# A change to a kernel

A Trainium2 kernel in raw Bass. Each change is traced through the code before it is run; then its result is given, and at the end why.

## The inputs

From the reference program:

~~~python
kernel_name = 'mk_macaron_d2_jaxref_r4_62ea2a'
~~~

The reference program's inputs, by name, type and shape:

~~~text
L0_attn_x: float32 [2, 2048, 256]
L0_attn_Wq: float32 [256, 256]
L0_attn_Wk: float32 [256, 256]
L0_attn_Wv: float32 [256, 256]
L0_attn_Wo: float32 [256, 256]
L0_ffn_gate_w: float32 [2, 256]
L0_ffn_w1: float32 [2, 256, 1024]
L0_ffn_b1: float32 [2, 1024]
L0_ffn_w2: float32 [2, 1024, 256]
L0_ffn_b2: float32 [2, 256]
L0_ffn_sw1: float32 [256, 1024]
L0_ffn_sb1: float32 [1024]
L0_ffn_sw2: float32 [1024, 256]
L0_ffn_sb2: float32 [256]
L1_attn_W_qkv: float32 [256, 256]
L1_attn_W_o: float32 [256, 256]
L1_ffn_w_gate: float32 [704, 256]
L1_ffn_w_up: float32 [704, 256]
L1_ffn_w_down: float32 [256, 704]
~~~

## The kernel

This version passes the check below. Parts that the changes do not touch are left out, as marked.

~~~python
from contextlib import ExitStack
import concourse.bass as bass
from concourse import mybir
F32 = mybir.dt.float32
F32R = mybir.dt.float32r
BF16 = mybir.dt.bfloat16
I32 = mybir.dt.int32
ALU = mybir.AluOpType
ACT = mybir.ActivationFunctionType
AX = mybir.AxisListType
P = 128
LN_EPS = 1e-5
CLIP = 1e-6
QB = 16
FP4_MAX = 6.0
SCALE_FLOOR = 1e-12
class Lanes:
    def __init__(self, nc, ctx):
        self.nc = nc
        self.names = ("tensor", "vector", "scalar", "gpsimd", "sync")
        self.sem = {n: ctx.enter_context(nc.semaphore(f"{n}_done")) for n in self.names}
        self.value = {}
        self.met = {n: {} for n in self.names}
        self.queue = {n: [] for n in self.names}
    def bump(self, sem, by):
        key = id(sem)
        self.value[key] = self.value.get(key, 0) + by
        return sem, self.value[key]
    def waits(self, lane, after):
        need = {}
        for token in after:
            if token is None:
                continue
            sem, value = token
            if value > need.get(id(sem), (sem, 0))[1]:
                need[id(sem)] = (sem, value)
        out = []
        for key, (sem, value) in need.items():
            if self.met[lane].get(key, 0) < value:
                self.met[lane][key] = value
                out.append((sem, value))
        return out
    def do(self, lane, make, after=(), signal=True):
        waits = self.waits(lane, after)
        token = self.bump(self.sem[lane], 1) if signal else None
        self.queue[lane].append((waits, make, self.sem[lane] if signal else None, 1))
        return token
    def pe(self, make, after=(), signal=False):
        return self.do("tensor", make, after, signal)
    def dve(self, make, after=()):
        return self.do("vector", make, after)
    def act(self, make, after=()):
        return self.do("scalar", make, after)
    def pool(self, make, after=()):
        return self.do("gpsimd", make, after)
    def dma(self, sem, out, in_, after=(), lane="sync"):
        waits = self.waits(lane, after)
# ... lines 58 to 60 left out
    def run(self):
        queue, self.queue = self.queue, {n: [] for n in self.names}
        def emit(engine, items):
            for waits, make, sem, by in items:
# ... lines 65 to 67 left out
                if sem is not None:
# ... lines 69 to 75 left out
class Slots:
    def __init__(self, buffers):
        self.buffers = list(buffers)
        self.readers = [[] for _ in self.buffers]
        self.turn = 0
    def take(self):
        i = self.turn % len(self.buffers)
        self.turn += 1
        free, self.readers[i] = self.readers[i], []
        return self.buffers[i], free, self.readers[i]
def build_program(nc, A):
    x_in = A["L0_attn_x"]
    nb, L, D = x_in.shape
    T = nb * L // P
    TB = L // P
    KD = D // P
# ... lines 92 to 94 left out
    H1 = A["L1_ffn_w_gate"].shape[0]
    C1 = (H1 + P - 1) // P
    R1 = H1 - (C1 - 1) * P
    NH = 16
    DH = D // NH
    GT = 4
    G = T // GT
    GW = GT * P
    HPP = P // DH
    assert D == KD * P and KD == 2 and DH == 16 and L % GW == 0 and NE == 3
    with ExitStack() as ctx:
        ln = Lanes(nc, ctx)
        def sb(name, shape, dt=F32, scope=ctx):
            return scope.enter_context(nc.sbuf_tensor(name, shape, dt))
# ... lines 109 to 111 left out
        x = sb("x", [P, T, D])
        stats = sb("stats", [P, T, 6])
        mv = sb("mv", [P, T, 2])
        std = sb("std", [P, T])
        rstd = sb("rstd", [P, T])
        eps = sb("eps", [P, 1])
        ident = sb("ident", [P, P])
        wgT = sb("wgT", [P, KD, H1])
        wuT = sb("wuT", [P, KD, H1])
        wdT = sb("wdT", [P, C1, D])
# ... lines 122 to 126 left out
        x_ready = [None] * T
        stats_ready = [None] * T
        def tile_stats(t, after):
            a = ln.dve(lambda e: e.bn_stats(stats[:, t, :], x[:, t, :]), after)
            stats_ready[t] = ln.dve(lambda e: e.bn_aggr(mv[:, t, :], stats[:, t, :]), [a])
        def inverse_std(t0, n):
            a = ln.act(lambda e: e.activation(std[:, t0:t0 + n], mv[:, t0:t0 + n, 1], ACT.Sqrt, bias=eps[:, 0:1]),
                       [eps_ready] + stats_ready[t0:t0 + n])
            return ln.dve(lambda e: e.reciprocal(rstd[:, t0:t0 + n], std[:, t0:t0 + n]), [a])
        def normalise(t, out, after):
            return ln.dve(lambda e: e.tensor_scalar(out, x[:, t, :], mv[:, t, 0:1], rstd[:, t:t + 1],
                                                    ALU.subtract, ALU.mult), after)
        eps_ready = ln.dve(lambda e: e.memset(eps[:], LN_EPS))
        z = ln.pool(lambda e: e.memset(ident[:], 0.0))
        ident_ready = ln.pool(lambda e: e.affine_select(out=ident[:], in_=ident[:], compare_op=ALU.not_equal,
                                                        fill=1.0, base=0, pattern=[[-1, P]],
                                                        channel_multiplier=1), [z])
        xin = x_in.rearrange("b (t p) d -> p (b t) d", p=P)
        for g in range(G):
            s = sem(f"x_in{g}")
            tok = ln.dma(s, x[:, g * GT:(g + 1) * GT, :], xin[:, g * GT:(g + 1) * GT, :])
            for t in range(g * GT, (g + 1) * GT):
                x_ready[t] = tok
        INV_MAX = 1.0 / FP4_MAX
# ... lines 151 to 157 stand in the diff
            def blocks(ap):
                return ap.rearrange("p (k j) -> p k j", j=QB)
            def spread(ap):
# ... lines 161 to 173 stand in the diff
        def turn_attention_weights(names, outs, raws, PS):
            for name, out, (raw, free, raw_readers) in zip(names, outs, (raws.take() for _ in names)):
                got = ln.dma(sem(f"w_{name}"), raw[:], A[name].rearrange("(o p) i -> p o i", p=P), free)
                yield
                ps, free, readers = PS.take()
                psk = ps.rearrange("p (k n) -> p k n", k=KD)
                for o in range(KD):
                    for k in range(KD):
                        m = ln.pe(lambda e, o=o, k=k, psk=psk, raw=raw: e.transpose(
                            psk[:, k, o * P:(o + 1) * P], raw[:, o, k * P:(k + 1) * P], ident[:]),
                            [got, ident_ready] + free, signal=(o == k == KD - 1))
                raw_readers.append(m)
                c = ln.act(lambda e, out=out, psk=psk: e.activation(out, psk, ACT.Copy), [m])
                readers.append(c)
                weights_turned.append(c)
                yield
        weights_turned = []
        def quantise_swiglu_weights(scope, PS):
            tmp = {"b": sb("qw_b", [P, 3, H1 // QB], scope=scope), "y": sb("qw_y", [P, 3, H1], scope=scope)}
            gu = sb("gu_raw", [P, 2, C1, D], scope=scope)
            guq = Slots([sb(f"gu_q{i}", [P, D], scope=scope) for i in range(2)])
            dn = sb("dn_raw", [P, KD, H1], scope=scope)
            dnq = sb("dn_q", [P, H1], scope=scope)
            full = (C1 - 1) * P
            got = {}
            for m, name in enumerate(("L1_ffn_w_gate", "L1_ffn_w_up")):
                s = sem(f"w_{name}")
                ln.dma(s, gu[:, m, 0:C1 - 1, :], A[name][0:full, :].rearrange("(c p) i -> p c i", p=P))
                got[m] = ln.dma(s, gu[0:R1, m, C1 - 1, :], A[name][full:H1, :])
            got_down = ln.dma(sem("w_down"), dn[:], A["L1_ffn_w_down"].rearrange("(o p) i -> p o i", p=P))
            tmp_free = []
            def chunk(m, out, c):
                n = P if c < C1 - 1 else R1
                gq, gfree, greaders = guq.take()
                q = quantise(gu[0:n, m, c, :], D, n, tmp, gq[0:n], [got[m]] + gfree, list(tmp_free))
                tmp_free[:] = [q]
                yield
                ps, free, readers = PS.take()
                for k in range(KD):
                    tr = ln.pe(lambda e, k=k: e.transpose(ps[:, k * P:k * P + n], gq[0:n, k * P:(k + 1) * P],
                                                          ident[0:n, 0:n]), [q] + free, signal=(k == KD - 1))
                greaders.append(tr)
# ... lines 216 to 218 left out
                yield
            def down_half(o, q):
                for c in range(C1):
                    n = P if c < C1 - 1 else R1
                    ps, free, readers = PS.take()
                    tr = ln.pe(lambda e, n=n, c=c, ps=ps: e.transpose(ps[0:n, 0:P], dnq[:, c * P:c * P + n],
                                                                      ident[:]), [q] + free, signal=True)
                    readers.append(ln.act(lambda e, n=n, c=c, ps=ps: e.activation(
                        wdT[0:n, c, o * P:(o + 1) * P], ps[0:n, 0:P], ACT.Copy), [tr]))
                    yield
                dnq_free[:] = [tr]
            dnq_free = []
            for m, out in ((0, wgT), (1, wuT)):
                for c in range(C1):
                    yield from chunk(m, out, c)
            for o in range(KD):
                q = quantise(dn[:, o, :], H1, P, tmp, dnq[:], [got_down] + dnq_free, list(tmp_free))
                tmp_free[:] = [q]
                yield
                yield from down_half(o, q)
        def ffn0(tag):
            with ExitStack() as scope:
                w1 = [sb(f"w1{p}_{tag}", [P, NE, KD, H0], F32R, scope) for p in ("hi", "lo")]
                w2 = [sb(f"w2{p}_{tag}", [P, NE, C0, D], F32R, scope) for p in ("hi", "lo")]
                b1 = sb(f"b1_{tag}", [P, NE * C0], scope=scope)
                b2h = sb(f"b2h_{tag}", [P, D], scope=scope)
                gate_w = [sb(f"gate_{p}_{tag}", [P, KD, P], F32R, scope) for p in ("hi", "lo")]
                gcol = sb(f"gate_cols_{tag}", [P, KD, NE - 1], scope=scope)
                gdiff = sb(f"gate_diff_{tag}", [P, KD], scope=scope)
                XN = Slots([sb(f"xn{tag}{i}", [P, D], scope=scope) for i in range(2)])
                XT = Slots([[sb(f"xT{p}{tag}{i}", [P, KD, GW], F32R, scope) for p in ("hi", "lo")]
                            for i in range(2)])
                MK = Slots([sb(f"mask{tag}", [P, NE - 1, GW], scope=scope)])
                HB = Slots([sb(f"hid{tag}{i}", [P, GW], scope=scope) for i in range(2)])
                HS = Slots([[sb(f"hid{p}{tag}{i}", [P, GW], F32R, scope) for p in ("hi", "lo")] for i in range(3)])
                RAW = Slots([sb(f"raw{tag}{i}", [P, GW], scope=scope) for i in range(2)])
                HP = Slots([psum[:, i, :] for i in range(3)])
                TP = Slots([psum[:, 3, :]])
                OP = Slots([psum[:, 4:6, :], psum[:, 6:8, :]])
                s_raw = [sem(f"w_raw{tag}{i}") for i in range(2)]
                def staged(rows, n, src):
                    raw, free, readers = RAW.take()
# ... lines 261 to 277 left out
                raw, free, readers = RAW.take()
# ... lines 279 to 299 left out
                def split_weights(ex):
                    a1 = (A["L0_ffn_sw1"] if ex == 0 else A["L0_ffn_w1"][ex - 1]).rearrange("(k p) h -> p k h", p=P)
                    a2 = (A["L0_ffn_sw2"] if ex == 0 else A["L0_ffn_w2"][ex - 1]).rearrange("(c p) d -> p c d", p=P)
# ... lines 303 to 310 left out
                def one_split(src, dst, ready, key):
                    raw, free, readers = RAW.take()
# ... lines 313 to 356 left out
                def gate(g):
# ... lines 358 to 367 left out
                def product(ps, pairs, after):
                    n = len(pairs)
                    for k, ((ahi, alo), (bhi, blo)) in enumerate(pairs):
                        for j, (a, b) in enumerate(((ahi, bhi), (ahi, blo), (alo, bhi))):
                            last[0] = ln.pe(lambda e, a=a, b=b, k=k, j=j: e.matmul(
                                ps, a, b, start=(k == j == 0), stop=(k == n - 1 and j == 2)), after,
                                signal=(k == n - 1 and j == 2))
# ... lines 375 to 385 left out
                def group(g, late, split):
                    s = state[g]
                    xt = s["xt"]
                    ops, ofree, oreaders = OP.take()
                    pending = []
                    ahead = iter(())
# ... lines 392 to 394 left out
                    def down(ex, c, hs, ready, hreaders):
                        first, final = (ex, c) == (0, 0), (ex, c) == (NE - 1, C0 - 1)
                        hi, lo = hs
                        for i in range(GT):
                            for j, (a, b) in enumerate(((hi, 0), (hi, 1), (lo, 0))):
                                m = ln.pe(lambda e, i=i, j=j, a=a, b=b: e.matmul(
                                    ops[:, i // 2, (i % 2) * D:(i % 2 + 1) * D], a[:, i * P:(i + 1) * P],
                                    w2[b][:, ex, c, :], start=(first and i % 2 == 0 and j == 0),
                                    stop=(final and j == 2), skip_group_check=True),
                                    [ready, w2_ready[ex, c // 2]] + (ofree if first else []),
                                    signal=(i == GT - 1 and j == 2))
                        hreaders.append(m)
                        return m
                    def up(ex, c):
# ... lines 409 to 413 left out
                        hid, hfree, hreaders = HB.take()
# ... lines 415 to 434 left out
                    for ex in range(NE):
                        for c in range(C0):
# ... lines 437 to 441 left out
                            if g + 1 < G and step == 2 * C0:
                                ahead = prepare(g + 1)
# ... lines 444 to 463 left out
                late = lambda: None
                for g in range(G):
                    late = group(g, late, rest)
                late()
                ln.run()
        def attn0():
            with ExitStack() as scope:
# ... lines 471 to 483 left out
                def ring(name, shape, n):
                    return Slots([sb(f"{name}{i}", shape, scope=scope) for i in range(n)])
                XN, XT = ring("axn", [P, D], 2), ring("axT", [P, D], 2)
# ... lines 487 to 490 left out
                ST, DN = ring("ast", [P, KD, HPP, VW], 2), ring("adn", [P, 2, NH], 2)
                OS = ring("aos", [P, 4 * P], 2)
                AO, AOT = ring("aao", [P, D], 2), ring("aaoT", [P, D], 2)
# ... lines 494 to 505 left out
                PO = Slots([psum[:, 6, :]])
# ... lines 507 to 521 left out
                def s1_turn(t, f):
                    ps, pfree, preaders = MISC.take()
                    xn = f["xn"]
# ... lines 525 to 532 left out
                def s2_project(t, f):
                    xt = f["xt"]
# ... lines 535 to 561 left out
                def s3_heads(t, f):
                    qk = f["qk"]
                    pt, ptfree, ptreaders = PQT.take()
                    for j in range(2 * KD):
                        m = ln.pe(lambda e, j=j: e.transpose(pt[:, j * P:(j + 1) * P], qk[:, j * P:(j + 1) * P],
                                                             ident[:]), [f["qk_ok"]] + ptfree,
                                  signal=(j == 2 * KD - 1))
# ... lines 569 to 619 left out
                def s5_product(t, f):
                    qt, st, at, v = f["qt"], f["st"], f["at"], f["v"]
                    po, pofree, poreaders = PO.take()
# ... lines 623 to 630 left out
                    for h in range(NH):
                        r0 = h % 4 * VW
                        m = ln.pe(lambda e, h=h, r0=r0: e.matmul(
                            po[r0:r0 + VW, h // 4 * P:(h // 4 + 1) * P], v[:, h * V1:h * V1 + VW], at[:, h, :],
                            start=False, stop=(h // 4 == NH // 4 - 1), skip_group_check=True,
                            tile_position=(0, r0)), [f["at_ok"], vzero], signal=(h == NH - 1))
# ... lines 637 to 639 left out
                    f["os_ok"] = ln.act(lambda e: e.activation(os[:], po, ACT.Copy), [m] + osfree)
                    f["os"] = os
                    poreaders.append(f["os_ok"])
                def s6_divide(t, f):
                    os = f["os"]
                    pt, ptfree, ptreaders = PQT.take()
                    for q in range(NH // 4):
                        m = ln.pe(lambda e, q=q: e.transpose(pt[:, q * P:(q + 1) * P], os[:, q * P:(q + 1) * P],
                                                             ident[:]), [f["os_ok"]] + ptfree,
                                  signal=(q == NH // 4 - 1))
                    f["os_r"].append(m)
                    def divide():
# ... lines 652 to 655 left out
                        b = ln.dve(lambda e: e.reciprocal(dn[:, 1, :], dn[:, 0, :]), [b])
                        ao, aofree, f["ao_r"] = AO.take()
                        b = ln.dve(lambda e: e.tensor_tensor(
                            ao[:].rearrange("p (h e) -> p h e", h=NH), pov[:, :, 0:DH],
                            dn[:, 1, :].unsqueeze(2).to_broadcast([P, NH, DH]), ALU.mult), [b] + aofree)
# ... lines 661 to 664 left out
                def s7_turn(t, f):
                    ao = f["ao"]
                    ps, pfree, preaders = MISC.take()
                    for k in range(KD):
                        m = ln.pe(lambda e, k=k: e.transpose(ps[:, k * P:(k + 1) * P], ao[:, k * P:(k + 1) * P],
                                                             ident[:]), [f["ao_ok"]] + pfree, signal=(k == KD - 1))
# ... lines 671 to 675 left out
                def s8_output(t, f):
                    aot = f["aot"]
                    pv, vfree, vreaders = PV.take()
                    for k in range(KD):
                        m = ln.pe(lambda e, k=k: e.matmul(pv[:, 0:D], aot[:, k * P:(k + 1) * P], wo0T[:, k, :],
                                                          start=(k == 0), stop=(k == KD - 1)),
                                  [f["aot_ok"]] + vfree, signal=(k == KD - 1))
                    f["aot_r"].append(m)
                    def residual():
                        u = ln.dve(lambda e: e.tensor_tensor(x[:, t, :], pv[:, 0:D], x[:, t, :], ALU.add), [m])
                        vreaders.append(u)
                        x_ready[t] = u
                        tile_stats(t, [u])
                    return residual
                def at(n, stage):
                    return stage(n, C[n]) if 0 <= n < T else None
                weights = later()
                at(0, s5_before)
                for n in range(T + 8):
                    residual = at(n - 8, s8_output)
                    at(n - 5, s5_product)
                    at(n - 3, s3_heads)
                    if residual:
                        residual()
# ... lines 700 to 702 left out
                    scores = at(n - 4, s4_scores) or iter(())
                    next(scores, None)
                    next(scores, None)
                    at(n - 1, s1_turn)
                    divide = at(n - 6, s6_divide)
                    if n > 8:
                        next(weights, None)
                    elu = at(n - 2, s2_project)
                    if divide:
                        divide()
                    if n > 4:
                        at(n - 4, s5_before)
                    if n > 7:
                        next(weights, None)
                    for _ in scores:
                        pass
                    if elu:
                        elu()
                for _ in weights:
                    pass
# ... lines 723 to 740 stand in the diff
                PH = Slots([psum[:, 5:7, :]])
# ... lines 742 to 759 stand in the diff
                                                             ident[:]), [q] + pfree, signal=(k == KD - 1))
                    qreaders.append(m)
# ... lines 762 to 796 stand in the diff
                        n = P if c < C1 - 1 else R1
                        m = ln.pe(lambda e, c=c, n=n: e.transpose(phf[0:n, c * P:(c + 1) * P],
                                                                  hq[:, c * P:c * P + n], ident[:]),
                                  [q] + pfree, signal=(c == C1 - 1))
                    hqreaders.append(m)
                    ht, tfree, treaders = HT.take()
                    ln.act(lambda e: e.activation(ht[:, 0:C1 - 1, :],
                                                  phf[:, 0:(C1 - 1) * P].rearrange("p (c n) -> p c n", n=P),
# ... lines 805 to 810 stand in the diff
                        m = ln.pe(lambda e, c=c, n=n: e.matmul(po[:, 0:D], ht[0:n, c, :], wdT[0:n, c, :],
# ... lines 812 to 817 stand in the diff
                    x_ready[t] = u
                    if store:
# ... lines 820 to 835 stand in the diff
        def attn1():
            with ExitStack() as scope:
                NP = 6
                KR = NP * DH
                KM = KR + 3
                HG = 4
                NG = NH // HG
                IC = L // GW
                VW = 32
                KEY = [0, 0, 1, 0, 1, 2]
                QRY = [0, 1, 0, 2, 1, 0]
                XN = Slots([sb(f"sxn{i}", [P, D], scope=scope) for i in range(2)])
                XT = Slots([sb("sxT", [P, KD, GW], scope=scope)])
                PART = Slots([sb(f"spart{i}", [P, 3, GW], BF16, scope=scope) for i in range(2)])
                REST = Slots([sb(f"srest{i}", [P, GW], scope=scope) for i in range(2)])
                V1 = DH + 1
                VB = Slots([sb(f"sv{i}", [P, TB, NH * V1 + VW - V1], scope=scope) for i in range(2)])
                KS = Slots([sb(f"sks{i}", [P, HG, L], BF16, scope=scope) for i in range(2)])
                QS = Slots([sb(f"sqs{i}", [P, HG, L], BF16, scope=scope) for i in range(2)])
                PR = Slots([sb(f"spr{i}", [P, 2, GW], scope=scope) for i in range(3)])
                OT = Slots([sb("sot", [P, GW], scope=scope)])
                NR = HG * GT
                MX = Slots([sb(f"smx{i}", [P, NR], scope=scope) for i in range(2)])
                MXP = Slots([sb(f"smxp{i}", [P, NR, IC], scope=scope) for i in range(2)])
                MR = Slots([sb(f"smr{i}", [NR, P], scope=scope) for i in range(2)])
                MB = Slots([sb(f"smb{i}", [NR, 3, P], BF16, scope=scope) for i in range(2)])
                RD = Slots([sb(f"srd{i}", [P, GT, HG], scope=scope) for i in range(2)])
                AO = sb("sao", [P, TB, D], scope=scope)
                AOT = Slots([sb(f"saoT{i}", [P, D], scope=scope) for i in range(2)])
                parts = nc.dram_tensor("q_parts", [3, D, L * nb], BF16).ap()
                maxima = nc.dram_tensor("row_maxima", [nb * NG * IC, 3, NR, P], BF16).ap()
# ... lines 867 to 869 left out
                ST = Slots([psum[:, 0:2, :], psum[:, 2:4, :]])
                PM = Slots([psum[:, 4, :], psum[:, 5, :],psum[:, 7, :]])
                PO = Slots([psum[:, 6, :]])
                MISC = PM
                r = inverse_std(0, T)
# ... lines 875 to 882 left out
                def project(b, B):
# ... lines 884 to 887 left out
                    def turned(g, i, xt, tfree):
                        t = b * TB + g * GT + i
                        xn, xfree, xreaders = XN.take()
                        n = normalise(t, xn[:], [r, x_ready[t]] + xfree)
                        ps, pfree, preaders = MISC.take()
                        for k in range(KD):
                            m = ln.pe(lambda e, k=k: e.transpose(ps[:, k * P:(k + 1) * P], xn[:, k * P:(k + 1) * P],
                                                                 ident[:]), [n] + pfree, signal=(k == KD - 1))
                        xreaders.append(m)
                        c = ln.act(lambda e: e.activation(
                            xt[:, :, i * P:(i + 1) * P], ps[:, 0:D].rearrange("p (k n) -> p k n", k=KD), ACT.Copy),
# ... lines 899 to 901 left out
                    def query_parts(g, o, xt, c):
                        ps, pfree, preaders = MISC.take()
                        for k in range(KD):
                            m = ln.pe(lambda e, k=k: e.matmul(ps, wqkv1T[:, k, o * P:(o + 1) * P], xt[:, k, :],
                                                              start=(k == 0), stop=(k == KD - 1)),
                                      [c] + pfree, signal=(k == KD - 1))
# ... lines 908 to 921 left out
                    def values_of(g, i, xt):
                        ps, pfree, preaders = MISC.take()
                        for k in range(KD):
                            m = ln.pe(lambda e, k=k: e.matmul(ps[:, 0:D], xt[:, k, i * P:(i + 1) * P],
                                                              wqkv1T[:, k, :], start=(k == 0), stop=(k == KD - 1)),
                                      pfree, signal=(k == KD - 1))
# ... lines 928 to 932 left out
                    for g in range(IC):
                        xt, tfree, treaders = XT.take()
# ... lines 935 to 944 left out
                def stack(B, g):
                    b = B["b"]
                    ks, kfree, kreaders = KS.take()
                    qs, qfree, qreaders = QS.take()
                    s = s_stack[g % 2]
                    for dst, which, free in ((ks, KEY, kfree), (qs, QRY, qfree)):
                        for j, part in enumerate(which):
                            src = parts[part, g * HG * DH:(g + 1) * HG * DH, b * L:(b + 1) * L]
                            tok = ln.dma(s, dst[j * DH:(j + 1) * DH], src.rearrange("(h f) n -> f h n", f=DH),
                                         B["sent"][-KD:] + free)
                    return dict(ks=ks, qs=qs, ready=tok, readers=(kreaders, qreaders), g=g, B=B)
                def max_steps(S, ic, U):
                    ks, qs = S["ks"], S["qs"]
                    mxp, free, pr = MXP.take()
                    for h in range(HG):
                        for i in range(GT):
                            for jc in range(IC):
                                ps, pfree, preaders = PM.take()
                                q0 = (ic * GT + i) * P
                                m = ln.pe(lambda e, h=h, q0=q0, jc=jc, ps=ps: e.matmul(
                                    ps, qs[0:KR, h, q0:q0 + P], ks[0:KR, h, jc * GW:(jc + 1) * GW],
                                    start=True, stop=True), [S["ready"]] + pfree, signal=True)
                                a = ln.dve(lambda e, h=h, i=i, jc=jc, ps=ps: e.tensor_reduce(
                                    mxp[:, h * GT + i, jc:jc + 1], ps, AX.X, ALU.max), [m] + free)
                                preaders.append(a)
                                yield
                    mx, mfree, mreaders = MX.take()
                    a = ln.dve(lambda e: e.tensor_reduce(mx[:], mxp[:], AX.X, ALU.max, negate=True), [a] + mfree)
                    pr.append(a)
                    yield
                    ps, pfree, preaders = PM.take()
                    m = ln.pe(lambda e: e.transpose(ps[0:NR, 0:P], mx[:], ident[:]), [a] + pfree, signal=True)
                    mreaders.append(m)
                    mr, rfree, rreaders = MR.take()
                    mb, bfree, breaders = MB.take()
                    a = ln.dve(lambda e: e.tensor_copy(mb[:, 0, :], ps[0:NR, 0:P]), [m] + bfree)
                    a = ln.dve(lambda e: e.tensor_tensor(mr[:], ps[0:NR, 0:P], mb[:, 0, :], ALU.subtract),
                               [a] + rfree)
                    preaders.append(a)
                    a = ln.pool(lambda e: e.tensor_copy(mb[:, 1, :], mr[:]), [a])
                    a = ln.pool(lambda e: e.tensor_tensor(mb[:, 2, :], mr[:], mb[:, 1, :], ALU.subtract), [a])
                    rreaders.append(a)
                    there = ln.dma(s_max[U["n"] % 2], maxima[U["n"]].rearrange("j r n -> r j n"), mb[:], [a])
                    tok = ln.dma(s_max[U["n"] % 2], qs[KR:KM, :, ic * GW:(ic + 1) * GW],
                                 maxima[U["n"]].rearrange("j (h i) n -> j h (i n)", h=HG), [there])
                    breaders.append(tok)
                    U["max_ready"] = tok
                def attend(U, tail, fill):
                    S, ic = U["S"], U["ic"]
                    ks, qs, g, B = S["ks"], S["qs"], S["g"], S["B"]
                    v = B["v"]
                    po, ofree, oreaders = PO.take()
                    lagged = []
                    def scores(jt, hp):
                        st, sfree, sreaders = ST.take()
                        for i in range(2):
                            hq = 2 * hp + i
                            m = ln.pe(lambda e, i=i, hq=hq: e.matmul(
                                st[:, i, :], ks[0:KM, hq, jt * P:(jt + 1) * P],
                                qs[0:KM, hq, ic * GW:(ic + 1) * GW], start=True, stop=True),
                                [U["max_ready"], kone] + sfree, signal=(i == 1))
                        pr, pfree, prreaders = PR.take()
                        a = ln.act(lambda e: e.activation(pr[:], st, ACT.Exp, scale=float(DH) ** -0.5),
                                   [m] + pfree)
                        sreaders.append(a)
                        lagged.append((jt, hp, pr, a, prreaders))
                    def values(jt, hp, pr, ready, prreaders):
                        for i in range(2):
                            hq = 2 * hp + i
                            c0 = (g * HG + hq) * V1
                            m = ln.pe(lambda e, i=i, hq=hq, c0=c0: e.matmul(
                                po[32 * hq:32 * hq + VW, :], v[:, jt, c0:c0 + VW], pr[:, i, :],
                                start=(jt == 0), stop=(jt == TB - 1), tile_position=(0, 32 * hq)),
                                [ready, B["v_ready"]] + (ofree if jt == 0 else []), signal=(i == 1))
                        prreaders.append(m)
                        return m
                    for jt in range(TB):
                        for hp in range(HG // 2):
                            fill()
                            if len(lagged) > 2:
                                values(*lagged.pop(0))
                            fill()
# ... lines 1027 to 1029 left out
                    while lagged:
                        m = values(*lagged.pop(0))
                    ot, otfree, otreaders = OT.take()
                    c = ln.dve(lambda e: e.tensor_copy(ot[:], po), [m] + otfree)
                    oreaders.append(c)
                    for readers in (*S["readers"], B["v_readers"]):
                        readers.append(m)
                    def tail():
                        ps, pfree, preaders = MISC.take()
                        for i in range(GT):
                            m = ln.pe(lambda e, i=i: e.transpose(ps[:, i * P:(i + 1) * P], ot[:, i * P:(i + 1) * P],
                                                                 ident[:]), [c] + pfree, signal=(i == GT - 1))
                        otreaders.append(m)
                        rd, rfree, rreaders = RD.take()
                        w = ps.rearrange("p (t h e) -> p t h e", t=GT, h=HG)
                        a = ln.dve(lambda e: e.reciprocal(rd[:], w[:, :, :, DH]), [m] + rfree)
                        a = ln.dve(lambda e: e.tensor_tensor(
                            AO[:, ic * GT:(ic + 1) * GT, g * HG * DH:(g + 1) * HG * DH].rearrange(
                                "p t (h e) -> p t h e", h=HG), w[:, :, :, 0:DH],
                            rd[:].unsqueeze(3).to_broadcast([P, GT, HG, DH]), ALU.mult), [a] + ao_readers)
# ... lines 1050 to 1053 left out
                def output(b, B):
                    ao_readers.clear()
                    def tile_out(i, t):
                        ps, pfree, preaders = MISC.take()
                        for k in range(KD):
                            m = ln.pe(lambda e, k=k: e.transpose(ps[:, k * P:(k + 1) * P],
                                                                 AO[:, i, k * P:(k + 1) * P], ident[:]),
                                      [B["out"]] + pfree, signal=(k == KD - 1))
                        ao_readers.append(m)
                        aot, tfree, treaders = AOT.take()
                        c = ln.act(lambda e: e.activation(aot[:], ps[:, 0:D], ACT.Copy), [m] + tfree)
                        preaders.append(c)
                        yield
                        ps2, pfree, preaders = MISC.take()
                        for k in range(KD):
                            m = ln.pe(lambda e, k=k: e.matmul(ps2[:, 0:D], aot[:, k * P:(k + 1) * P], wo1T[:, k, :],
                                                              start=(k == 0), stop=(k == KD - 1)), [c] + pfree,
                                      signal=(k == KD - 1))
                        treaders.append(m)
                        u = ln.dve(lambda e: e.tensor_tensor(x[:, t, :], ps2[:, 0:D], x[:, t, :], ALU.add), [m])
                        preaders.append(u)
                        x_ready[t] = u
                        tile_stats(t, [u])
                        yield
                    for i in range(TB):
                        yield from tile_out(i, b * TB + i)
# ... lines 1080 to 1114 stand in the diff
                        old = tail
                        def tail(old=old, U=U):
                            old()
                            U["put"] = output(U["b"] - 1, batches[U["b"] - 1])
                        def fill(fill0=fill, U=U):
                            fill0()
                            if "put" in U:
                                next(U["put"], None)
# ... lines 1123 to 1129 stand in the diff
        out_dram = A["out"].rearrange("b (t p) d -> p (b t) d", p=P)
        s_out = sem("x_out")
        ready = {}
        def store(t, u):
            if t is None:
                last = (s_out, ln.value[id(s_out)])
                ln.queue["sync"].append((ln.waits("sync", [last]), lambda e: e.nop(), None, 0))
                return
            ready[t] = u
            if t % GT == GT - 1:
                g = t // GT
                ln.dma(s_out, out_dram[:, g * GT:(g + 1) * GT, :], x[:, g * GT:(g + 1) * GT, :], [u])
        with layer0:
            ffn0("a")
            attn0()
# ... lines 1145 to 1151 left out
def kernel(**inputs):
    import numpy as _np
    import concourse.bacc as _bacc
    from concourse import mybir as _mybir
    from concourse.bass_utils import run_bass_kernel_spmd as _run
    nc = _bacc.Bacc("TRN2", target_bir_lowering=False, num_devices=1)
    arrays, args = {}, {}
    for name in _INS:
        a = _np.ascontiguousarray(inputs[name])
        arrays[f"in_{name}_dram"] = a
        args[name] = nc.dram_tensor(f"in_{name}_dram", a.shape, _mybir.dt.from_np(a.dtype), kind="ExternalInput").ap()
    shape = inputs["L0_attn_x"].shape
    args["out"] = nc.dram_tensor("out_0_dram", shape, _mybir.dt.float32, kind="ExternalOutput").ap()
    build_program(nc, args)
    r = _run(nc, [arrays], core_ids=[0])
    return r.results[0]["out_0_dram"]
~~~

## The check

Each version is built for the chip and then run in the instruction-level simulator with its race detector on. The run must end, and the outputs must be finite and agree with the reference within bounds. A version can fail by a data race, a semaphore race, a deadlock, NaN or inf, wrong values, a read of memory that it has not written, or a refusal by the build. The simulator fills memory that was never written with NaN and refuses most reads of bytes that still belong to an earlier tile.

## Change 1, to the kernel above

~~~diff
--- before.py
+++ after.py
@@ -151,7 +151,14 @@
         BELOW = 1.0 - 2.0 ** -24
         EXPONENT = 0x7F800000
         MAGIC = 1.5 * 2.0 ** 22
-        def quantise(src, n, np_, tmp, out, after, free):
+        def quantise(*args):
+            steps = quantise_steps(*args)
+            while True:
+                try:
+                    next(steps)
+                except StopIteration as end:
+                    return end.value
+        def quantise_steps(src, n, np_, tmp, out, after, free):
             nbk = n // QB
             amax, s, rs = (tmp["b"][:np_, i, :nbk] for i in range(3))
             y, c, r = (tmp["y"][:np_, i, :n] for i in range(3))
@@ -161,13 +168,19 @@
                 return ap.unsqueeze(2).to_broadcast([np_, nbk, QB])
             a = ln.dve(lambda e: e.tensor_reduce(amax, blocks(src), AX.X, ALU.max, apply_absolute_value=True),
                        after + free)
+            yield
             a = ln.dve(lambda e: e.tensor_scalar(s, amax, INV_MAX, SCALE_FLOOR, ALU.mult, ALU.max), [a])
-            a2 = ln.dve(lambda e: e.reciprocal(rs, s), [a])
+            yield
+            a = ln.dve(lambda e: e.reciprocal(rs, s), [a])
+            yield
             a = ln.dve(lambda e: e.scalar_tensor_tensor(out=blocks(y), in0=blocks(src), scalar=BELOW,
-                                                        in1=spread(rs), op0=ALU.mult, op1=ALU.mult), [a2])
+                                                        in1=spread(rs), op0=ALU.mult, op1=ALU.mult), [a])
+            yield
             b = ln.dve(lambda e: e.tensor_scalar(c.bitcast(I32), y.bitcast(I32), EXPONENT, None,
                                                  ALU.bitwise_and), [a])
+            yield
             b = ln.dve(lambda e: e.tensor_scalar(c, c, 1.0, MAGIC, ALU.max, ALU.mult), [b])
+            yield
             b = ln.dve(lambda e: e.tensor_tensor(r, y, c, ALU.add), [b])
             b = ln.pool(lambda e: e.tensor_tensor(r, r, c, ALU.subtract), [b])
             return ln.pool(lambda e: e.tensor_tensor(blocks(out), blocks(r), spread(s), ALU.mult), [b])
@@ -723,18 +736,17 @@
                 ln.run()
         def ffn1(tag, store):
             with ExitStack() as scope:
-                N = 2
-                XN = Slots([sb(f"fxn{tag}{i}", [P, D], scope=scope) for i in range(N)])
-                XQ = Slots([sb(f"fxq{tag}{i}", [P, D], scope=scope) for i in range(N)])
-                XT = Slots([sb(f"fxT{tag}{i}", [P, D], scope=scope) for i in range(N)])
-                SG = Slots([sb(f"fsg{tag}{i}", [P, H1], scope=scope) for i in range(N)])
-                HB = Slots([sb(f"fh{tag}{i}", [P, H1], scope=scope) for i in range(N)])
-                HQ = Slots([sb(f"fhq{tag}{i}", [P, H1], scope=scope) for i in range(N)])
-                HT = Slots([sb(f"fhT{tag}{i}", [P, C1, P], scope=scope) for i in range(N)])
+                XN = Slots([sb(f"fxn{tag}{i}", [P, D], scope=scope) for i in range(2)])
+                XQ = Slots([sb(f"fxq{tag}{i}", [P, D], scope=scope) for i in range(4)])
+                XT = Slots([sb(f"fxT{tag}{i}", [P, D], scope=scope) for i in range(2)])
+                SG = Slots([sb(f"fsg{tag}{i}", [P, H1], scope=scope) for i in range(2)])
+                HB = Slots([sb(f"fh{tag}{i}", [P, H1], scope=scope) for i in range(2)])
+                HQ = Slots([sb(f"fhq{tag}{i}", [P, H1], scope=scope) for i in range(3)])
+                HT = Slots([sb(f"fhT{tag}{i}", [P, C1, P], scope=scope) for i in range(2)])
                 TMP = Slots([{"b": sb(f"fqb{tag}{i}", [P, 3, H1 // QB], scope=scope),
-                              "y": sb(f"fqy{tag}{i}", [P, 3, H1], scope=scope)} for i in range(N)])
+                              "y": sb(f"fqy{tag}{i}", [P, 3, H1], scope=scope)} for i in range(2)])
                 TMX = Slots([{"b": sb(f"fxb{tag}{i}", [P, 3, D // QB], scope=scope),
-                              "y": sb(f"fxy{tag}{i}", [P, 3, D], scope=scope)} for i in range(N)])
+                              "y": sb(f"fxy{tag}{i}", [P, 3, D], scope=scope)} for i in range(2)])
                 PG = Slots([psum[:, 0:2, :]])
                 PU = Slots([psum[:, 2:4, :]])
                 PX = Slots([psum[:, 4, :]])
@@ -742,18 +754,21 @@
                 PO = Slots([psum[:, 7, :]])
                 HW = H1 // 2
                 r = inverse_std(0, T)
-                st = {}
-                def quantised_input(t):
+                xq_of, xt_of, gate_of, h_of, hq_of, ht_of = ({} for _ in range(6))
+                def halves(ap):
+                    return ap.rearrange("p (j n) -> p j n", j=2)
+                def quantise_x(t):
                     xn, xfree, xreaders = XN.take()
                     n = normalise(t, xn[:], [r, x_ready[t]] + xfree)
+                    yield
                     tmp, tmfree, tmreaders = TMX.take()
                     xq, qfree, qreaders = XQ.take()
-                    q = quantise(xn[:], D, P, tmp, xq[:], [n] + qfree, tmfree)
+                    q = yield from quantise_steps(xn[:], D, P, tmp, xq[:], [n] + qfree, tmfree)
                     xreaders.append(q)
                     tmreaders.append(q)
-                    st[t] = (xq, q, qreaders)
-                def gate_up(t):
-                    xq, q, qreaders = st.pop(t)
+                    xq_of[t] = (xq, q, qreaders)
+                def turn_x(t):
+                    xq, q, qreaders = xq_of.pop(t)
                     ps, pfree, preaders = PX.take()
                     for k in range(KD):
                         m = ln.pe(lambda e, k=k: e.transpose(ps[:, k * P:(k + 1) * P], xq[:, k * P:(k + 1) * P],
@@ -762,35 +777,41 @@
                     xt, tfree, treaders = XT.take()
                     c = ln.act(lambda e: e.activation(xt[:], ps[:, 0:D], ACT.Copy), [m] + tfree)
                     preaders.append(c)
-                    out = []
-                    for ring, w in ((PG, wgT), (PU, wuT)):
-                        pg, gfree, greaders = ring.take()
-                        for j in range(2):
-                            for k in range(KD):
-                                m = ln.pe(lambda e, j=j, k=k, pg=pg, w=w: e.matmul(
-                                    pg[:, j, 0:HW], xt[:, k * P:(k + 1) * P], w[:, k, j * HW:(j + 1) * HW],
-                                    start=(k == 0), stop=(k == KD - 1)), [c] + gfree,
-                                    signal=(j == 1 and k == KD - 1))
-                        out.append((pg, m, greaders))
+                    xt_of[t] = (xt, c, treaders)
+                def product(t, ring, w):
+                    xt, c, treaders = xt_of[t]
+                    pg, gfree, greaders = ring.take()
+                    for j in range(2):
+                        for k in range(KD):
+                            m = ln.pe(lambda e, j=j, k=k: e.matmul(
+                                pg[:, j, 0:HW], xt[:, k * P:(k + 1) * P], w[:, k, j * HW:(j + 1) * HW],
+                                start=(k == 0), stop=(k == KD - 1)), [c] + gfree,
+                                signal=(j == 1 and k == KD - 1))
                     treaders.append(m)
-                    (pg, mg, greaders), (pu, mu, ureaders) = out
+                    return pg, m, greaders
+                def silu(t, pg, m, greaders):
                     sg, sfree, sreaders = SG.take()
-                    def halves(ap):
-                        return ap.rearrange("p (j n) -> p j n", j=2)
-                    a = ln.act(lambda e: e.activation(halves(sg[:]), pg[:, :, 0:HW], ACT.Silu), [mg] + sfree)
+                    a = ln.act(lambda e: e.activation(halves(sg[:]), pg[:, :, 0:HW], ACT.Silu), [m] + sfree)
                     greaders.append(a)
+                    gate_of[t] = (sg, a, sreaders)
+                def hidden(t, pu, m, ureaders):
+                    sg, a, sreaders = gate_of.pop(t)
                     h, hfree, hreaders = HB.take()
                     b = ln.dve(lambda e: e.tensor_tensor(halves(h[:]), pu[:, :, 0:HW], halves(sg[:]), ALU.mult),
-                               [a, mu] + hfree)
+                               [a, m] + hfree)
                     ureaders.append(b)
                     sreaders.append(b)
+                    h_of[t] = (h, b, hreaders)
+                def quantise_h(t):
+                    h, b, hreaders = h_of.pop(t)
                     tmp, tmfree, tmreaders = TMP.take()
                     hq, hqfree, hqreaders = HQ.take()
-                    q = quantise(h[:], H1, P, tmp, hq[:], [b] + hqfree, tmfree)
+                    q = yield from quantise_steps(h[:], H1, P, tmp, hq[:], [b] + hqfree, tmfree)
                     hreaders.append(q)
                     tmreaders.append(q)
-                    return hq, q, hqreaders
-                def down(t, hq, q, hqreaders):
+                    hq_of[t] = (hq, q, hqreaders)
+                def turn_h(t):
+                    hq, q, hqreaders = hq_of.pop(t)
                     ph, pfree, preaders = PH.take()
                     phf = ph.rearrange("p b n -> p (b n)")
                     for c in range(C1):
@@ -805,6 +826,9 @@
                                                   ACT.Copy), [m] + tfree)
                     a = ln.act(lambda e: e.activation(ht[0:R1, C1 - 1, :], phf[0:R1, (C1 - 1) * P:C1 * P], ACT.Copy))
                     preaders.append(a)
+                    ht_of[t] = (ht, a, treaders)
+                def down(t):
+                    ht, a, treaders = ht_of.pop(t)
                     po, ofree, oreaders = PO.take()
                     for c in range(C1):
                         n = P if c < C1 - 1 else R1
@@ -812,6 +836,8 @@
                                                                start=(c == 0), stop=(c == C1 - 1)), [a] + ofree,
                                   signal=(c == C1 - 1))
                     treaders.append(m)
+                    return po, m, oreaders
+                def residual(t, po, m, oreaders):
                     u = ln.dve(lambda e: e.scalar_tensor_tensor(out=x[:, t, :], in0=po[:, 0:D], scalar=0.5,
                                                                 in1=x[:, t, :], op0=ALU.mult, op1=ALU.add), [m])
                     oreaders.append(u)
@@ -820,16 +846,49 @@
                         store(t, u)
                     else:
                         tile_stats(t, [u])
-                quantised_input(0)
-                back = None
-                for t in range(T):
+                def alternate(*streams):
+                    streams = list(streams)
+                    while streams:
+                        for steps in tuple(streams):
+                            if next(steps, streams) is streams:
+                                streams.remove(steps)
+                            else:
+                                yield
+                AHEAD = 3
+                LAG = 3
+                STEPS_BEFORE_HIDDEN = 11
+                for _ in alternate(*(quantise_x(t) for t in range(AHEAD))):
+                    pass
+                turn_x(0)
+                late = None
+                for t in range(T + LAG):
+                    if t < T:
+                        gate = product(t, PG, wgT)
+                        silu(t, *gate)
+                    if t >= LAG:
+                        turn_h(t - LAG)
+                    if late:
+                        residual(*late)
+                        late = None
+                    streams = []
+                    if t + AHEAD < T:
+                        streams.append(quantise_x(t + AHEAD))
+                    if 1 <= t <= T:
+                        streams.append(quantise_h(t - 1))
+                    steps = alternate(*streams)
+                    for _ in range(STEPS_BEFORE_HIDDEN):
+                        next(steps, None)
+                    if t < T:
+                        up = product(t, PU, wuT)
+                        xt_of.pop(t)
+                        hidden(t, *up)
+                    for _ in steps:
+                        pass
                     if t + 1 < T:
-                        quantised_input(t + 1)
-                    hq = gate_up(t)
-                    if back:
-                        down(*back)
-                    back = (t,) + hq
-                down(*back)
+                        turn_x(t + 1)
+                    if t >= LAG:
+                        late = (t - LAG,) + down(t - LAG)
+                residual(*late)
                 if store:
                     store(None, None)
                 ln.run()
@@ -1080,35 +1139,37 @@
                 batches = [dict(b=b) for b in range(nb)]
                 units = [dict(b=b, g=g, ic=ic, n=(b * NG + g) * IC + ic)
                          for b in range(nb) for g in range(NG) for ic in range(IC)]
-                def open_unit(U):
-                    if U["ic"] == 0:
-                        open_unit.stack = stack(batches[U["b"]], U["g"])
-                    U["S"] = open_unit.stack
-                    return max_steps(U["S"], U["ic"], U)
                 def drain(steps):
                     for _ in steps:
                         pass
+                aside = iter(())
+                def all_maxima():
+                    for U in units:
+                        if U["ic"] == 0:
+                            if U["g"] == 0:
+                                drain(aside)
+                            S = stack(batches[U["b"]], U["g"])
+                        U["S"] = S
+                        yield from max_steps(S, U["ic"], U)
+                STEPS = HG * GT * IC + 1
+                LEAD = STEPS // 4
+                FILLS = TB * HG
                 drain(project(0, batches[0]))
-                drain(open_unit(units[0]))
+                ahead = all_maxima()
+                for _ in range(STEPS + LEAD):
+                    next(ahead)
                 tail = lambda: None
-                aside = iter(())
                 for n, U in enumerate(units):
                     if (U["g"], U["ic"]) == (0, 1) and U["b"] + 1 < nb:
                         aside = project(U["b"] + 1, batches[U["b"] + 1])
-                    if n + 1 < len(units):
-                        V_ = units[n + 1]
-                        if V_["ic"] == 0 and V_["g"] == 0:
-                            drain(aside)
-                        ahead = open_unit(V_)
-                    else:
-                        ahead = iter(())
                     turn = [0]
-                    def fill():
+                    taken = [0]
+                    def fill(turn=turn, taken=taken):
                         turn[0] += 1
-                        next(ahead, None)
-                        if turn[0] % 5 == 0:
+                        while taken[0] * FILLS < turn[0] * STEPS:
+                            taken[0] += 1
                             next(ahead, None)
-                        if turn[0] > 6 and turn[0] % 4 == 0 or U.get("hurry"):
+                        if turn[0] > 6 and turn[0] % 4 == 0:
                             next(aside, None)
                     first_of_batch = U["g"] == 0 and U["ic"] == 0 and U["b"] > 0
                     if first_of_batch:
@@ -1123,7 +1184,6 @@
                     tail = attend(U, tail, fill)
                     if first_of_batch:
                         drain(U["put"])
-                    drain(ahead)
                 tail()
                 drain(output(nb - 1, batches[nb - 1]))
                 ln.run()
~~~

### Trace

1. Hunks in order.
 - `quantise` becomes a driver over a new generator `quantise_steps`: same DVE and Pool instructions, with a `yield` between the DVE ones. Scratch is `tmp["b"]` and `tmp["y"]`.
 - `ffn1` rings: XQ goes from 2 to 4 and HQ from 2 to 3. XN, XT, SG, HB, HT, TMP and TMX stay at 2.
 - `ffn1` body is cut into `quantise_x`, `turn_x`, `product`, `silu`, `hidden`, `quantise_h`, `turn_h`, `down` and `residual`, passing state by dicts. PSUM banks are unchanged: PG 0-1, PU 2-3, PX 4, PH 5-6, PO 7.
 - The new driver is `alternate`, with AHEAD = 3 and LAG = 3.
 - `attn1`: `open_unit` is replaced by one generator, `all_maxima`, that runs ahead of `attend`. It touches KS, QS, MX, MXP, MR, MB, PM and `aside`.

2. Is the `quantise_steps` chain still ordered? Formerly the reciprocal gave `a2` and the multiply waited on it. Now both are named `a`, and `[a]` at the multiply is the reciprocal's token. The bitwise op waits on the multiply. The chain within one call is the same, and `return end.value` hands the last Pool token back. Operands and engines are unchanged. Within a call nothing is lost.

3. How does a ring protect a slot? `take` does `free, self.readers[i] = self.readers[i], []` and returns the fresh list. A wait exists only if the previous holder appended its reader before the next holder's waits are built. With generators this depends on how many calls are open at once.

4. The prologue: `for _ in alternate(*(quantise_x(t) for t in range(AHEAD)))` opens three generators. `alternate` takes one `next` from each in turn. First round:
 - t=0: `XN.take()` has turn 0, so slot 0 with free `[]`. `normalise(0)` writes fxn0, then `yield`.
 - t=1: turn 1, slot 1. `normalise(1)` writes fxn1, then `yield`.
 - t=2: turn 2, and 2 % 2 = 0, so slot 0 again. What is in `readers[0]`? It is the list held by t=0. `xreaders.append(q)` comes only after `yield from quantise_steps` ends, so the list is empty. `normalise(2)` writes fxn0 waiting only on `[r, x_ready[2]]`.
 So fxn0 is overwritten with tile 2 before any instruction of tile 0's quantisation has been issued.

5. Second round. t=0 takes TMX slot 0 and XQ slot 0, and issues `tensor_reduce` over `blocks(src)` with src = fxn0, waiting on `[n]`, the token of `normalise(0)`. The DVE token of `normalise(2)` is two higher and is not waited for. The Trainium skill says that the DVE's drain does not make a same-engine read after a write safe without a semaphore, so this read is unordered against that write. Even when it lands late, it reads tile 2's values for tile 0.

6. Does TMX have the same overlap? It also has two slots. In round two, t=2 takes turn 2, slot 0, while t=0's `tmreaders` is still empty, so `tmfree` is empty. Both calls share `amax, s, rs` and `y, c, r`. In round three t=0's `tensor_scalar(s, amax, ...)` reads an amax that t=2's reduce has written since, again with no wait on that token.

7. Is any of this across engines, so that queue order cannot help? Follow the last round. t=0 issues on DVE `tensor_tensor(r, y, c, ALU.add)`, then on Pool `tensor_tensor(r, r, c, ALU.subtract)`, which reads and writes r of TMX slot 0, and then Pool `blocks(r), spread(s)`. Next t=1 issues its own end in slot 1. Then t=2 issues DVE `tensor_tensor(r, y, c, ALU.add)`, which writes the same r, waiting only on `[b]`, t=2's own DVE token. Nothing makes DVE wait for t=0's Pool token: `tmfree` was still empty when t=2's waits were built in step 6. A Pool read and write of r stands against a DVE write of r, on different engines, with no semaphore between them. Nor can the exit of t=0 help, since its `tmreaders.append(q)` comes after t=2's waits on `tmfree` were built. XQ, with four slots, is distinct for the three.

8. Does the main loop add to it? Only one `quantise_x` is open per iteration, and the `for _ in steps` drain finishes it before the next. Its slot's list then holds a Pool token, so those trips wait. `quantise_h` uses TMP, a separate ring. HQ with 3 slots: iteration t takes the slot of tile t-4, whose `turn_h` was issued at t-1. XT: `turn_x(t+1)` takes the slot of t-1, whose readers hold both `product` tokens. These close.

9. PX, PH and PO: `late` issues `residual`, and so `oreaders.append(u)`, before the next `down` takes PO. PG's `greaders` gets the Silu token before the next take. These close too.

10. `attn1`: the lead is one unit plus STEPS // 4. With IC at least 2, as the `(0, 1)` test assumes, the stack of g+1 is built while unit IC-2 of g is attended, after group g-1 has appended its readers to KS and QS. `max_ready` of unit 0 is set on next number STEPS+1, inside the STEPS + LEAD prologue. `drain(aside)` sees the rebound name through the closure. No fault is visible in the printed lines.

11. Weighing: steps 4 to 7 give three open calls on two-slot rings, certain on every schedule because the emission order is fixed. The values for tile 0 would be wrong as well, but the unordered accesses to fxn0 and TMX slot 0, the Pool against DVE one above all, are met while the kernel runs, before any output is compared. The forecast is a data race in the prologue of `ffn1`.

Verdict before the run: it fails with a data race (chance of passing: 3 in 100).

### Result

The version failed with a data race.

~~~text
RaceCondition: Single-core race (core 0)
WRITE(fxna0) without proper synchronization with prior op WRITE(fxna0) which is DVE instruction #1577, but this WRITE is only synchronized with DVE instructions through #1576.
Prior Instruction I-16762 : DVE TensorScalarPtr wait:S[vector_done]>=1576 out=[dt.float32@fxna0_set:[[256, 128], [1, 256]]] in=[dt.float32@x_set:[[8192, 128], [1, 256]], dt.float32@mv_set:[[64, 128], [1, 1]], dt.float32@rstd_set:[[32, 128], [1, 1]]] op0=AluOpType.subtract reverse0=False op1=AluOpType.mult reverse1=False apply_transpose=False is_tensor_scalar_addr=False is_scalar_tensor_tensor=False is_tensor_tensor_scan=False negate_second_output=False  update:S[vector_done]++1
Current Instruction I-16764 : DVE TensorScalarPtr out=[dt.float32@fxna0_set:[[256, 128], [1, 256]]] in=[dt.float32@x_set+512:[[8192, 128], [1, 256]], dt.float32@mv_set+4:[[64, 128], [1, 1]], dt.float32@rstd_set+2:[[32, 128], [1, 1]]] op0=AluOpType.subtract reverse0=False op1=AluOpType.mult reverse1=False apply_transpose=False is_tensor_scalar_addr=False is_scalar_tensor_tensor=False is_tensor_tensor_scan=False negate_second_output=False  update:S[vector_done]++1
~~~

## Trying a fix

Step 4 found it: DVE instruction #1577 (I-16762) is `normalise(0)` writing fxna0, and I-16764, reading `x_set+512`, is `normalise(2)` writing it again, synchronized only through #1576. Step 6 covers TMX. Both rings need three slots for `AHEAD = 3` open calls.

~~~diff
--- before.py
+++ after.py
@@ -737,5 +737,5 @@
         def ffn1(tag, store):
             with ExitStack() as scope:
-                XN = Slots([sb(f"fxn{tag}{i}", [P, D], scope=scope) for i in range(2)])
+                XN = Slots([sb(f"fxn{tag}{i}", [P, D], scope=scope) for i in range(3)])
                 XQ = Slots([sb(f"fxq{tag}{i}", [P, D], scope=scope) for i in range(4)])
                 XT = Slots([sb(f"fxT{tag}{i}", [P, D], scope=scope) for i in range(2)])
@@ -747,5 +747,5 @@
                               "y": sb(f"fqy{tag}{i}", [P, 3, H1], scope=scope)} for i in range(2)])
                 TMX = Slots([{"b": sb(f"fxb{tag}{i}", [P, 3, D // QB], scope=scope),
-                              "y": sb(f"fxy{tag}{i}", [P, 3, D], scope=scope)} for i in range(2)])
+                              "y": sb(f"fxy{tag}{i}", [P, 3, D], scope=scope)} for i in range(3)])
                 PG = Slots([psum[:, 0:2, :]])
                 PU = Slots([psum[:, 2:4, :]])
~~~

Tiles 0, 1 and 2 now hold distinct XN and TMX slots. In the main loop tile t+3 takes tile t's slot, whose reader list already holds the final Pool token. The cost is 1024 + 192 + 3072 = 4288 bytes per partition, which `ffn1` should have room for beside its scope. The remaining risk is a later fault in `attn1`, where the longer lead meets lines that are left out. Chance of passing: 90 in 100.

The patched version passed the check.

The pass confirms that three slots in XN and TMX end the reported race, and the check met no other fault behind it; the patched version was not run on a chip. It cures the fault and keeps the prologue's interleaving, giving up 4288 bytes per partition. Three slots are needed only while three calls are open at once: finishing tile 0's call before opening tile 2's would do with two. Neither hunk was tested alone.

## Why change 1 failed

The rule comes from the code and the message: a ring's wait exists only if the old holder appended its reader before the next holder's waits are built, and the checker wants a wait or an explicit drain even between two DVE writes. The kernel before the change ran `quantised_input` to its end each time, so each reader was listed before its slot came round again.

A chip would be harmed: tile 0's `tensor_reduce` is queued behind tile 2's overwrite of its source, and Pool and DVE share `r` unordered (not run).

The trace in hindsight. The forecast was right, and step 4 decided it.

Step 11 ranks "the Pool against DVE one above all"; the check stopped earlier, at two DVE writes of `fxna0`.

The TMX overlaps of steps 6 and 7 follow from the code; the run stopped before them. The patched version has neither, since the three open calls now hold three different TMX slots.

Recounted and correct: HQ's slot of tile t-4 turned at t-1, XT's slot of t-1, and `max_ready` on next number STEPS+1. Step 10 assumes IC of at least 2; the passing run shows no failure there.

To carry over. When straight-line calls become interleaved generators, count how many are open at once against each ring's slots, and check that the old holder appends its reader before the slot is taken again.
